# Early first-pass scores for block 0, the idle-time matmuls on the tensor engine around them, and the bias copies at the hand-over from project to attention

A Trainium2 kernel in raw Bass, reviewed for correctness before it was run.

## The reference

~~~python
import numpy as np
import jax
import jax.numpy as jnp
def _softmax(x, axis=-1):
    return jax.nn.softmax(x, axis=axis)
def _gelu(x):
    return jax.nn.gelu(x, approximate=True)
def _silu(x):
    return jax.nn.silu(x)
def _sigmoid(x):
    return jax.nn.sigmoid(x)
def _layernorm(x, axis=-1, eps=1e-05):
    m = jnp.mean(x, axis=axis, keepdims=True)
    v = jnp.var(x, axis=axis, keepdims=True)
    return (x - m) / jnp.sqrt(v + eps)
def _scatter_add(tgt, idx, src, axis=0):
    return tgt.at[idx].add(src)
def _segment_sum(src, seg, n):
    return jax.ops.segment_sum(src, seg, n)
kernel_name = 'mk_seq_postln_d1_jaxref_r4_68da40'
def setup_inputs(seed: int=0):
    np.random.seed(seed)
    _w = jnp.asarray
    def _L0_attn_setup():
        import jax, jax.numpy as jnp
        from jax import lax
        import numpy as np
        import math
        EMBED_DIM = 256
        NUM_HEADS = 16
        REDUCTION = 2
        key = jax.random.key(seed)
        ks = jax.random.split(key, 11)
        B, N, C = (2, 1024, EMBED_DIM)
        s = 1.0 / math.sqrt(C)
        return {'x': jax.random.normal(ks[0], (B, N, C), jnp.float32), 'q_w': jax.random.normal(ks[1], (C, C), jnp.float32) * s, 'q_b': jax.random.normal(ks[2], (C,), jnp.float32) * s, 'k_w': jax.random.normal(ks[3], (C, C), jnp.float32) * s, 'k_b': jax.random.normal(ks[4], (C,), jnp.float32) * s, 'v_w': jax.random.normal(ks[5], (C, C), jnp.float32) * s, 'v_b': jax.random.normal(ks[6], (C,), jnp.float32) * s, 'conv_w': jax.random.normal(ks[7], (C, 1, 3), jnp.float32) * 0.5, 'conv_b': jax.random.normal(ks[8], (C,), jnp.float32) * 0.1, 'out_w': jax.random.normal(ks[9], (C, C), jnp.float32) * s, 'out_b': jax.random.normal(ks[10], (C,), jnp.float32) * s}
    _L0_attn_in = _L0_attn_setup()
    def _L0_ffn_setup():
        import jax, jax.numpy as jnp
        import numpy as np
        B, S, H, F, G = (8, 512, 256, 1024, 128)
        EPS = 1e-05
        def _dequant(q, scales, g):
            K, N = q.shape
            w = (q.astype(jnp.float32) - 128.0).reshape(K // g, g, N) * scales[:, None, :]
            return w.reshape(K, N)
        key = jax.random.key(seed)
        ks = jax.random.split(key, 8)
        x = jax.random.normal(ks[0], (B, S, H), dtype=jnp.float32)
        ln_gamma = jnp.ones((H,), jnp.float32)
        ln_beta = jnp.zeros((H,), jnp.float32)
        fc1_q = jax.random.randint(ks[1], (H, F), 0, 64, dtype=jnp.int32)
        fc2_q = jax.random.randint(ks[2], (F, H), 0, 64, dtype=jnp.int32)
        fc1_scales = jax.random.uniform(ks[3], (H // G, F), jnp.float32) * 0.02 + 0.001
        fc2_scales = jax.random.uniform(ks[4], (F // G, H), jnp.float32) * 0.02 + 0.001
        fc1_bias = jax.random.normal(ks[5], (F,), jnp.float32) * 0.02
        fc2_bias = jax.random.normal(ks[6], (H,), jnp.float32) * 0.02
        return {'x': x, 'ln_gamma': ln_gamma, 'ln_beta': ln_beta, 'fc1_q': fc1_q, 'fc1_scales': fc1_scales, 'fc1_bias': fc1_bias, 'fc2_q': fc2_q, 'fc2_scales': fc2_scales, 'fc2_bias': fc2_bias}
    _L0_ffn_in = _L0_ffn_setup()
    _d = {'L0_attn_x': _L0_attn_in['x'], 'L0_attn_q_w': _L0_attn_in['q_w'], 'L0_attn_q_b': _L0_attn_in['q_b'], 'L0_attn_k_w': _L0_attn_in['k_w'], 'L0_attn_k_b': _L0_attn_in['k_b'], 'L0_attn_v_w': _L0_attn_in['v_w'], 'L0_attn_v_b': _L0_attn_in['v_b'], 'L0_attn_conv_w': _L0_attn_in['conv_w'], 'L0_attn_conv_b': _L0_attn_in['conv_b'], 'L0_attn_out_w': _L0_attn_in['out_w'], 'L0_attn_out_b': _L0_attn_in['out_b'], 'L0_ffn_ln_gamma': _L0_ffn_in['ln_gamma'], 'L0_ffn_ln_beta': _L0_ffn_in['ln_beta'], 'L0_ffn_fc1_q': _L0_ffn_in['fc1_q'], 'L0_ffn_fc1_scales': _L0_ffn_in['fc1_scales'], 'L0_ffn_fc1_bias': _L0_ffn_in['fc1_bias'], 'L0_ffn_fc2_q': _L0_ffn_in['fc2_q'], 'L0_ffn_fc2_scales': _L0_ffn_in['fc2_scales'], 'L0_ffn_fc2_bias': _L0_ffn_in['fc2_bias']}
    _x0 = _d['L0_attn_x']
    _d['L0_attn_x'] = jax.random.normal(jax.random.fold_in(jax.random.key(seed), 1), (8, 2048, 256), dtype=_x0.dtype)
    del _x0
    return _d
def reference(L0_attn_x, L0_attn_q_w, L0_attn_q_b, L0_attn_k_w, L0_attn_k_b, L0_attn_v_w, L0_attn_v_b, L0_attn_conv_w, L0_attn_conv_b, L0_attn_out_w, L0_attn_out_b, L0_ffn_ln_gamma, L0_ffn_ln_beta, L0_ffn_fc1_q, L0_ffn_fc1_scales, L0_ffn_fc1_bias, L0_ffn_fc2_q, L0_ffn_fc2_scales, L0_ffn_fc2_bias):
    def _L0_attn_ref(x, q_w, q_b, k_w, k_b, v_w, v_b, conv_w, conv_b, out_w, out_b):
        import jax, jax.numpy as jnp
        from jax import lax
        import numpy as np
        import math
        EMBED_DIM = 256
        NUM_HEADS = 16
        REDUCTION = 2
        B, N, C = x.shape
        H = NUM_HEADS
        D = C // H
        scale = 1.0 / math.sqrt(D)
        q = x @ q_w.T + q_b
        xd = jnp.transpose(x, (0, 2, 1))
        xd = lax.conv_general_dilated(xd, conv_w, window_strides=(REDUCTION,), padding=[(1, 1)], feature_group_count=C, dimension_numbers=('NCH', 'OIH', 'NCH'))
        xd = xd + conv_b[None, :, None]
        xd = jnp.transpose(xd, (0, 2, 1))
        k = xd @ k_w.T + k_b
        v = xd @ v_w.T + v_b
        Nk = k.shape[1]
        q = q.reshape(B, N, H, D).transpose(0, 2, 1, 3)
        k = k.reshape(B, Nk, H, D).transpose(0, 2, 1, 3)
        v = v.reshape(B, Nk, H, D).transpose(0, 2, 1, 3)
        att = jnp.einsum('bhnd,bhmd->bhnm', q, k) * scale
        att = jax.nn.softmax(att, axis=-1)
        out = jnp.einsum('bhnm,bhmd->bhnd', att, v)
        out = out.transpose(0, 2, 1, 3).reshape(B, N, C)
        return out @ out_w.T + out_b
    def _L0_ffn_ref(x, ln_gamma, ln_beta, fc1_q, fc1_scales, fc1_bias, fc2_q, fc2_scales, fc2_bias):
        import jax, jax.numpy as jnp
        import numpy as np
        B, S, H, F, G = (8, 512, 256, 1024, 128)
        EPS = 1e-05
        def _dequant(q, scales, g):
            K, N = q.shape
            w = (q.astype(jnp.float32) - 128.0).reshape(K // g, g, N) * scales[:, None, :]
            return w.reshape(K, N)
        residual = x
        mu = jnp.mean(x, axis=-1, keepdims=True)
        var = jnp.mean(jnp.square(x - mu), axis=-1, keepdims=True)
        h = (x - mu) * jax.lax.rsqrt(var + EPS) * ln_gamma + ln_beta
        hf = h.reshape(-1, H)
        w1 = _dequant(fc1_q, fc1_scales, G)
        y = hf @ w1 + fc1_bias
        y = jax.nn.silu(y)
        w2 = _dequant(fc2_q, fc2_scales, G)
        z = y @ w2 + fc2_bias
        return residual + 0.5 * z.reshape(residual.shape)
    x = L0_attn_x
    x = _layernorm(x + _L0_attn_ref(x, L0_attn_q_w, L0_attn_q_b, L0_attn_k_w, L0_attn_k_b, L0_attn_v_w, L0_attn_v_b, L0_attn_conv_w, L0_attn_conv_b, L0_attn_out_w, L0_attn_out_b), axis=-1)
    x = _layernorm(x + _L0_ffn_ref(x, L0_ffn_ln_gamma, L0_ffn_ln_beta, L0_ffn_fc1_q, L0_ffn_fc1_scales, L0_ffn_fc1_bias, L0_ffn_fc2_q, L0_ffn_fc2_scales, L0_ffn_fc2_bias), axis=-1)
    return x
_drawn_inputs = setup_inputs
def setup_inputs(seed=0):
    import zlib
    import numpy as np
    out = dict(_drawn_inputs(seed))
    spreads = {'L0_ffn_ln_gamma': (1.0, 0.2), 'L0_ffn_ln_beta': (0.0, 0.1)}
    factors = {'L0_attn_q_b': 26.569,
     'L0_attn_k_b': 200.0,
     'L0_attn_v_b': 3.293,
     'L0_attn_conv_b': 2.745,
     'L0_attn_out_b': 2.714,
     'L0_ffn_fc1_bias': 63.989,
     'L0_ffn_fc2_bias': 200.0}
    for name, (base, spread) in spreads.items():
        noise = np.random.default_rng([zlib.crc32(name.encode()), seed]).standard_normal(out[name].shape)
        drawn = base * np.exp(spread * noise) if base else spread * noise
        out[name] = jnp.asarray(drawn.astype(out[name].dtype))
    for name, factor in factors.items():
        out[name] = (out[name] * factor).astype(out[name].dtype)
    return out
~~~

## The kernel before

This version passed the check below.

Parts that the change does not touch are left out, as marked.

~~~python
from contextlib import ExitStack
import concourse.bass as bass
from concourse import mybir
F32 = mybir.dt.float32
F32R = mybir.dt.float32r
I32 = mybir.dt.int32
ALU = mybir.AluOpType
ACT = mybir.ActivationFunctionType
AX = mybir.AxisListType
P = 128
B, N, C = 8, 2048, 256
H, D = 16, 16
NK = N // 2
F = 1024
QB = 512
NB = B * N // QB
BPB = N // QB
CC = C // P
FC = F // P
TT = QB // P
KB = QB // 2
KT = NK // P
G = 4
HG = H // G
KROWS = 3 * D
HALF = P // 2
VC = 2 * D
DEN = NB * H // P
STEPS = G * KT
LEAD = 14
EARLY = 5
EPS = 1e-5
QB_C, KB_C, VB_C, CB_C, GA_C, BE_C, CW_C, B1_C = 0, 2, 4, 6, 8, 10, 12, 18
NCOLS = B1_C + FC
OB_R, B2_R, S1_R, S2_R = 0, C, 2 * C, 2 * C + CC * F
NROWS = S2_R + FC * C
def build_layer(nc, x, x_c, wq_t, wk_t, wv_t, wo_t, w1_q, w2_q, cols, rows, out):
    x_blk = x.rearrange("(n t p) c -> n p t c", t=TT, p=P)
    out_blk = out.rearrange("(n t p) c -> n p t c", t=TT, p=P)
    scratch = lambda name, shape: nc.dram_tensor(name, shape, F32, kind="Internal").ap()
    q_hi_d, q_lo_d = scratch("q_hi_d", [NB, C, QB]), scratch("q_lo_d", [NB, C, QB])
    k_hi_d, k_lo_d = scratch("k_hi_d", [B, C, NK]), scratch("k_lo_d", [B, C, NK])
    v_d = scratch("v_d", [B, P, G, KT * HG * D])
    x_cols = x_c.rearrange("b (c p) n -> b p c n", p=P)
    o_d = scratch("o_d", [NB, H, VC, QB])
    rden_d = scratch("rden_d", [NB, H, QB])
    all_dens = o_d.rearrange("n h c t -> (n h) c t")[:, D, :].rearrange("(k p) t -> k p t", p=P)
    all_rdens = rden_d.rearrange("n h t -> (n h) t").rearrange("(k p) t -> k p t", p=P)
    with ExitStack() as whole:
        keep = lambda name, shape, dt=F32: whole.enter_context(nc.sbuf_tensor(name, shape, dt))
        col = keep("col", [P, NCOLS])
        ident = keep("ident", [P, P])
# ... lines 53 to 55 left out
        b1 = keep("b1", [P, FC])
        ob = keep("ob", [P, TT, C])
        b2_half = keep("b2_half", [P, TT, C])
        qb_scaled = keep("qb_scaled", [P, CC])
        minus_half = keep("minus_half", [P, TT])
        with ExitStack() as until_finish:
            room = lambda name, shape, dt=F32: until_finish.enter_context(nc.sbuf_tensor(name, shape, dt, side="right"))
            q_s = [room(f"q_s{g}", [P, 2, QB], F32R) for g in range(G)]
            k_s = [room(f"k_s{g}", [P, 2, NK], F32R) for g in range(G)]
            v_s = [room(f"v_s{g}", [P, KT, HG, VC]) for g in range(G)]
            q_loaded = [until_finish.enter_context(nc.semaphore(f"q_loaded{g}")) for g in range(G)]
            kv_loaded = [until_finish.enter_context(nc.semaphore(f"kv_loaded{g}")) for g in range(G)]
            w_int, w_s = room("w_int", [P, CC, F], I32), room("w_s", [P, CC, F])
            w1_f = room("w1_f", [P, CC, F])
            first_ps = [until_finish.enter_context(nc.psum_tensor(f"first_ps{i}", [P, 2, NK // 2], F32)) for i in range(2)]
            half_max = [room(f"half_max{i}", [P, 2, 2 * TT, 2]) for i in range(2)]
            first_mm, first_used = (until_finish.enter_context(nc.semaphore(n)) for n in ("first_mm", "first_used"))
            w_loaded = until_finish.enter_context(nc.semaphore("w_loaded"))
            with ExitStack() as until_attention:
                wq, wk, wv = (until_attention.enter_context(nc.sbuf_tensor(n, [P, CC, C], F32, side="right")) for n in ("wq", "wk", "wv"))
                project(nc, locals())
            two = range(2)
            mark = lambda name: whole.enter_context(nc.semaphore(name))
# ... lines 79 to 92 left out
def stage(nc):
    ctx = ExitStack()
    sb = lambda name, shape, dt=F32: ctx.enter_context(nc.sbuf_tensor(name, shape, dt))
    ps = lambda name, shape: ctx.enter_context(nc.psum_tensor(name, shape, F32))
    sem = lambda name: ctx.enter_context(nc.semaphore(name))
    return ctx, sb, ps, sem
def load_q(sp, e, n, g):
    for h in range(2):
        for r, src in enumerate((e["q_hi_d"], e["q_hi_d"], e["q_lo_d"])):
            heads = src[n][g * HG * D:(g + 1) * HG * D, :].rearrange("(a h d) t -> h d a t", h=2, d=D)
            at = h * HALF + r * D
            sp.dma_start(e["q_s"][g][at:at + D, :, :].bitcast(F32), heads[h]).then_inc(e["q_loaded"][g], 16)
def load_kv(sp, e, b, g):
    for h in range(2):
        for r, src in enumerate((e["k_hi_d"], e["k_lo_d"], e["k_hi_d"])):
            heads = src[b][g * HG * D:(g + 1) * HG * D, :].rearrange("(a h d) t -> h d a t", h=2, d=D)
            at = h * HALF + r * D
            sp.dma_start(e["k_s"][g][at:at + D, :, :].bitcast(F32), heads[h]).then_inc(e["kv_loaded"][g], 16)
    vs = e["v_d"][b][:, g, :].rearrange("p (a d) -> p a d", d=D)
    sp.dma_start(e["v_s"][g][:, :, :, :].rearrange("p t h c -> p (t h) c")[:, :, 0:D], vs).then_inc(e["kv_loaded"][g], 16)
# ... lines 113 to 122 left out
def load_w1(pool, e):
    pool.dma_start(e["w_int"][:, :, :], e["w1_q"].rearrange("(a p) n -> p a n", p=P)).then_inc(e["w_loaded"], 16)
    for c in range(CC):
        scales = e["rows"][:, S1_R + c * F:S1_R + (c + 1) * F]
        pool.dma_start(e["w_s"][:, c, :], scales.to_broadcast([P, F])).then_inc(e["w_loaded"], 16)
def load_w2(pool, e):
    pool.dma_start(e["w_int"][:, :, :].rearrange("p c n -> p (c n)").rearrange("p (a n) -> p a n", n=C),
                 e["w2_q"].rearrange("(a p) n -> p a n", p=P)).then_inc(e["w_loaded"], 16)
    for c in range(CC):
        scales = e["rows"][:, S2_R + c * F:S2_R + (c + 1) * F]
        pool.dma_start(e["w_s"][:, c, :], scales.to_broadcast([P, F])).then_inc(e["w_loaded"], 16)
def project(nc, e):
    x_cols, col, wq, wk, wv, qb_scaled, v_s = (e[k] for k in ("x_cols", "col", "wq", "wk", "wv", "qb_scaled", "v_s"))
# ... lines 136 to 140 left out
    with ctx:
# ... lines 142 to 168 left out
        ST = 5 * 16
        CU = 2 * CC
# ... lines 171 to 178 left out
        def _(sp):
# ... lines 180 to 208 left out
            for j in range(1, BPB):
                load(0, j)
            sp.dma_start(row[:, :], e["rows"][:, 0:S1_R]).then_inc(ob_loaded, 16)
            sp.dma_start(wo[:, :, :], by_row(e["wo_t"])).then_inc(ob_loaded, 16)
            with sp.Fori(0, B - 1) as b:
# ... lines 214 to 233 left out
            for i in two:
                sp.wait_ge(stored[i], 1 + ST * NB // 2)
        @block.tensor
        def _(pe):
            def products(b, j):
                m, i = BPB * b + j, j % 2
                pe.wait_ge(x_loaded[j], 16 * (b + 1))
                for h in range(CC):
                    pe.wait_ge(q_up, CC * m + h + 1)
                    for c in range(CC):
                        last = pe.matmul(q_ps[h][:, :], wq[:, c, h * P:(h + 1) * P], x_t[j][:, c, :],
                                         start=c == 0, stop=c == CC - 1)
                    last.then_inc(q_mm, 1)
                pe.wait_ge(conv_up, 1 + CU * m + CU)
                pe.wait_ge(k_up, 1 + CC * m)
                for h in range(CC):
                    for c in range(CC):
                        last = pe.matmul(k_ps[:, h, :], wk[:, c, h * P:(h + 1) * P], conv[i][:, c, :],
                                         start=c == 0, stop=c == CC - 1)
                last.then_inc(k_mm, 1)
                pe.wait_ge(v_up, 3 + 2 * m)
                for t in range(KB // P):
                    for c in range(CC):
                        last = pe.matmul(v_ps[:, t, :], conv[i][:, c, t * P:(t + 1) * P], wv[:, c, :],
                                         start=c == 0, stop=c == CC - 1)
                last.then_inc(v_mm, 1)
            pe.wait_ge(wqkv_loaded, 3 * 16)
            each_block(pe, products)
            def bias_rows():
                pe.wait_ge(consts, 3)
                pe.wait_ge(ob_loaded, 2 * 16)
                pe.wait_ge(vb_up, CC)
                pe.wait_ge(q_up, CC * NB + CC)
                pe.matmul(bias_ps[:, 1, :], half[:, :], row[:, B2_R:B2_R + C], start=True, stop=True).then_inc(bias_up, 1)
                for c in range(CC):
                    pe.matmul(bias_ps[:, 0, :], vb_wide[:, c, :], wo[:, c, :], start=c == 0, stop=False)
                pe.matmul(bias_ps[:, 0, :], ones[0:1, :], row[:, OB_R:OB_R + C], start=False, stop=True).then_inc(bias_up, 1)
            pe.wait_ge(q_loaded[0], 6 * 16)
            pe.wait_ge(kv_loaded[0], 7 * 16)
            for part in range(EARLY):
                t, a = part // 2, part % 2
                for keys in two:
                    if part > 0:
                        pe.wait_ge(first_used, 2 * (part - 1) + keys + 1)
                    for h in two:
                        at = slice(h * HALF, h * HALF + KROWS)
                        last = pe.matmul(first_ps[keys][:, h, :], q_s[0][at, a, t * P:(t + 1) * P],
                                         k_s[0][at, a, keys * 512:(keys + 1) * 512], start=True, stop=True)
                    last.then_inc(first_mm, 1)
                if part == 0:
                    bias_rows()
            pe.sem_inc(first_used, 2)
        @block.scalar
        def _(act):
            def products_out(b, j):
                m, i = BPB * b + j, j % 2
                act.wait_ge(lo_up, 1 + 2 * m)
                for h in range(CC):
                    act.wait_ge(q_mm, 1 + CC * m + h + 1 + CC)
                    nc.scalar.activation(q_f[i][:, h, :], q_ps[h][:, :], ACT.Identity,
                                         bias=qb_scaled[:, h:h + 1], scale=float(D) ** -0.5).then_inc(q_up, 1)
                act.wait_ge(k_mm, m + 1)
                for h in range(CC):
                    nc.scalar.activation(k_f[i][:, h, :], k_ps[:, h, :], ACT.Identity,
                                         bias=col[:, KB_C + h:KB_C + h + 1]).then_inc(k_up, 1)
                act.wait_ge(stored[i], 1 + BPB * ST // 2 * b + ST * (j // 2))
                act.wait_ge(v_mm, 1 + m + 2)
                nc.scalar.activation(v_f[i][:, :, :, :].rearrange("p g t x -> p t g x"),
                                     v_ps[:, :, :].rearrange("p t (g x) -> p t g x", g=G), ACT.Copy).then_inc(v_up, 2)
            act.sem_inc(q_up, CC)
            act.wait_ge(qb_up, 1)
            each_block(act, products_out)
        @block.vector
        def _(dve):
            def convolve(b, j):
                m, i = BPB * b + j, j % 2
                dve.wait_ge(conv_up, 1 + CU * m)
                dve.wait_ge(v_mm, 1 + m)
                dve.wait_ge(x_loaded[j], 16 * (b + 1))
                w = lambda c, k: col[:, CW_C + 3 * c + k:CW_C + 3 * c + k + 1]
                for c in range(CC):
                    dve.tensor_scalar(acc[0][:, c, :], x_t[j][:, c, 0:QB:2], w(c, 1), col[:, CB_C + c:CB_C + c + 1],
                                      ALU.mult, ALU.add).then_inc(acc_up, 1)
                for c in range(CC):
                    dve.wait_ge(acc_up, 2 * CC * m + c + 1)
                    dve.scalar_tensor_tensor(out=acc[1][:, c, :], in0=x_t[j][:, c, 1:QB:2], scalar=w(c, 2),
                                             in1=acc[0][:, c, :], op0=ALU.mult, op1=ALU.add).then_inc(acc_up, 1)
                for c in range(CC):
                    dve.wait_ge(acc_up, 2 * CC * m + CC + c + 1)
                    dve.scalar_tensor_tensor(out=conv[i][:, c, 1:KB], in0=x_t[j][:, c, 1:QB - 1:2], scalar=w(c, 0),
                                             in1=acc[1][:, c, 1:KB], op0=ALU.mult, op1=ALU.add).then_inc(conv_up, 1)
                    if j == 0:
                        dve.tensor_copy(conv[i][:, c, 0:1], acc[1][:, c, 0:1]).then_inc(conv_up, 1)
                    else:
# ... lines 328 to 330 left out
            def upper_halves(b, j):
# ... lines 332 to 334 left out
                dve.tensor_copy(q_hi[i][:, :, :], q_f[i][:, :, :]).then_inc(hi_up, 1)
                dve.wait_ge(k_up, 1 + CC * m + CC)
                dve.tensor_copy(k_hi[i][:, :, :], k_f[i][:, :, :]).then_inc(hi_up, 1)
            for g in range(G):
                dve.memset(v_s[g][:, :, :, :], 1.0).then_inc(ones_up, 1)
            dve.wait_ge(col_loaded, 16)
            dve.tensor_scalar(qb_scaled[:, :], col[:, QB_C:QB_C + CC], float(D) ** -0.5, None, ALU.mult).then_inc(qb_up, 1)
            dve.wait_ge(consts, 3)
            for c in range(CC):
                dve.tensor_scalar(vb_wide[:, c, :], ones[:, :], col[:, VB_C + c:VB_C + c + 1], None,
                                  ALU.mult).then_inc(vb_up, 1)
            convolve(0, 0)
            with dve.Fori(0, B - 1) as b:
                for j in range(BPB):
                    convolve(b + (j + 1) // BPB, (j + 1) % BPB)
                    upper_halves(b, j)
            for j in range(BPB):
                if j + 1 < BPB:
                    convolve(B - 1, j + 1)
                upper_halves(B - 1, j)
            for part in range(EARLY):
                t, a = part // 2, part % 2
                for keys in two:
                    dve.wait_ge(first_mm, 2 * part + keys + 1)
                    dve.reduce_max(half_max[0][:, :, a * TT + t, keys], first_ps[keys][:, :, :], AX.X).then_inc(first_used, 1)
            dve.wait_ge(bias_up, 2)
            dve.tensor_copy(b2_half[:, :, :], bias_ps[:, 1, :].unsqueeze(1).to_broadcast([P, TT, C]))
            dve.tensor_copy(ob[:, :, :], bias_ps[:, 0, :].unsqueeze(1).to_broadcast([P, TT, C]))
        @block.gpsimd
        def _(pool):
            pool.memset(ones[:, :], 1.0).then_inc(consts, 1)
            pool.memset(half[:, :], 0.5).then_inc(consts, 1)
            pool.memset(minus_half[:, :], -0.5).then_inc(consts, 1)
            pool.memset(ident[:, :], 0.0).then_inc(masked, 1)
            pool.wait_ge(masked, 1)
            pool.affine_select(out=ident[:, :], in_=ident[:, :], compare_op=ALU.not_equal, fill=1.0, base=0,
                               pattern=[[-1, P]], channel_multiplier=1).then_inc(masked, 1)
            pool.wait_ge(masked, 2)
            for g in range(G):
                for h in range(2):
                    pool.memset(k_s[g][h * HALF + 2 * D:(h + 1) * HALF, :, :].bitcast(F32), 1.0).then_inc(masked, 1)
            pool.wait_ge(masked, 2 + 2 * G)
            with pool.Fori(0, B) as b:
                for j in range(BPB):
                    m, i = BPB * b + j, j % 2
                    pool.wait_ge(stored[i], 1 + BPB * ST // 2 * b + ST * (j // 2))
                    pool.wait_ge(hi_up, 2 * m + 1)
                    pool.tensor_tensor(q_lo[i][:, :, :], q_f[i][:, :, :], q_hi[i][:, :, :].bitcast(F32),
                                       ALU.subtract).then_inc(lo_up, 1)
# ... lines 384 to 386 left out
def attention(nc, e):
    o_d, all_dens, all_rdens, ident, q_s, k_s, v_s, q_loaded, kv_loaded = (
        e[k] for k in ("o_d", "all_dens", "all_rdens", "ident", "q_s", "k_s", "v_s", "q_loaded", "kv_loaded"))
    x_res, num, rden, r1, x1, hid, h_hi, h_lo, shift, stats, mv, var_e, rstd, wo, ob, b2_half, minus_half = (
        e[k] for k in ("x_res", "num", "rden", "r1", "x1", "hid", "h_hi", "h_lo", "shift", "stats", "mv", "var_e", "rstd",
                       "wo", "ob", "b2_half", "minus_half"))
    in_loaded, st, pw, shifted, attn_up, xob_up, proj_mm, r1_up, x1_up, x1b_up, hid_up, ht_mm, hhi_up, hlo_up = (
        e[k] for k in ("in_loaded", "st", "pw", "shifted", "attn_up", "xob_up", "proj_mm", "r1_up", "x1_up", "x1b_up",
                       "hid_up", "ht_mm", "hhi_up", "hlo_up"))
    col, b1, w_int, w_s, w1_f, w_loaded = (e[k] for k in ("col", "b1", "w_int", "w_s", "w1_f", "w_loaded"))
    w1_hi, w1_lo, w2_hi, w2_lo = (e[k] for k in ("w1_hi", "w1_lo", "w2_hi", "w2_lo"))
    first_ps, half_max, first_mm, first_used = (e[k] for k in ("first_ps", "half_max", "first_mm", "first_used"))
    ctx, sb, ps, sem = stage(nc)
    with ctx:
        two, groups = range(2), range(G)
        RING = 3
        DEEP = 3
        probs = [sb(f"probs{i}", [P, HG, QB]) for i in range(DEEP)]
        SQ = 32
        neg_max = [sb(f"neg_max{i}", [P, SQ], F32R) for i in two]
        max_row = [sb(f"max_row{i}", [P, SQ]) for i in two]
        o_sb = [sb("o_sb0", [P, QB])[:, :], hid[:, 0:QB // C, :].rearrange("p a c -> p (a c)")]
        dens = [w_s[:, k // 2, k % 2 * QB:(k % 2 + 1) * QB] for k in range(DEN - 1)]
        score_ps = [ps(f"score_ps{i}", [P, QB]) for i in range(RING)]
        pv_ps = ps("pv_ps", [P, QB])
        m_loaded = [sem(f"m_loaded{g}") for g in groups]
        o_stored = [sem(f"o_stored{i}") for i in two]
        maxed, blank, row_up = (sem(n) for n in ("maxed", "neg_max_blank", "row_up"))
        scored, exped, pv_done, o_up = (sem(n) for n in ("scored", "exped", "pv_done", "o_up"))
        den_loaded, rden_up, rden_stored = sem("early_den_loaded"), sem("early_rden_up"), sem("early_rden_stored")
        begun = sem("sp_begun2")
        w_up, w_used, b1_mm, b1_up = sem("w_up"), sem("w_used"), sem("b1_mm"), sem("b1_up")
        QL, KVL, ML, OS = 6 * 16, 7 * 16, 2 * (P // SQ) * 16, 16
        half_rows = range(2)
        LD = (1 + 2 * CC) * 16
        ROWS_AT = STEPS - 7
        warm = sb("warm", [P, 1])
        FIRSTS = 2 * STEPS * NB
        TURN = (2 * KT - 1 - LEAD) % KT
        CUT = (QB * 5 // 8, QB * 3 // 8)
        def bank(k):
            return score_ps[k % RING]
        block = ctx.enter_context(nc.Block())
        @block.sync
        def _(sp):
# ... lines 432 to 440 left out
            def one_block(n, refill, next_kv):
                for g in groups:
                    if refill and next_kv is None:
                        sp.wait_ge(scored, 4 * (STEPS * n + KT * (g + 1)))
                        sp.wait_ge(begun, 1)
                        load_q(sp, e, n + 1, g)
                    elif refill:
                        sp.wait_ge(pv_done, STEPS * n + KT * (g + 1) + DEEP)
                        sp.wait_ge(begun, 1)
                        load_kv(sp, e, next_kv, g)
# ... lines 451 to 493 left out
            for i in two:
                sp.wait_ge(o_stored[i], 1 + OS * NB * G // 2)
        @block.tensor
        def _(pe):
            def first(n, part, u):
# ... lines 499 to 506 left out
                if h == 0:
                    pe.wait_ge(first_used, 2 * (STEPS * n + part) + keys + 1)
                at = slice(h * HALF, h * HALF + KROWS)
                done = pe.matmul(first_ps[keys][:, h, :], q_s[g][at, a, t * P:(t + 1) * P],
                                 k_s[g][at, a, keys * 512:(keys + 1) * 512], start=True, stop=True)
                if h == 1:
                    done.then_inc(first_mm, 1)
            def score(n, s, u):
                n, s = (n + 1, s - STEPS) if s >= STEPS else (n, s)
                g, t, a, h = s // KT, s % KT, u // 2, u % 2
# ... lines 517 to 521 left out
                pe.matmul(bank(k)[:, :], k_s[g][at, a, t * P:(t + 1) * P],
                          q_s[g][at, a, :], start=True, stop=True).then_inc(scored, 1)
            def weigh(n, s, part):
                g, t = s // KT, s % KT
                k = STEPS * n + s
                if part == 0:
                    if t == 0:
                        pe.wait_ge(o_up, 1 + G * n + g)
                    pe.wait_ge(exped, 4 * (k + 1) + RING)
                queries = slice(0, CUT[s % 2]) if part == 0 else slice(CUT[s % 2], QB)
                for h in range(HG):
                    last = pe.matmul(pv_ps[h * VC:(h + 1) * VC, queries], v_s[g][:, t, h, :], probs[k % DEEP][:, h, queries],
                                     start=t == 0 and part == 0, stop=t == KT - 1, skip_group_check=True)
                if part == 1:
                    last.then_inc(pv_done, 1)
            def again(s, keys):
                if s == STEPS - LEAD and keys == 0:
                    pe.wait_ge(first_used, FIRSTS + 2)
                for h in range(2):
                    at = slice(h * HALF, h * HALF + KROWS)
                    pe.matmul(first_ps[1][:, h, :], q_s[G - 1][at, 0, 0:P], k_s[G - 1][at, 0, keys * 512:(keys + 1) * 512],
                              start=True, stop=True)
            def first_rows(t):
                if t == 0:
                    pe.wait_ge(attn_up, 1)
                    pe.wait_ge(first_used, FIRSTS + 1)
                for c in range(CC):
                    last = pe.matmul(first_ps[0][:, t // 2, t % 2 * C:(t % 2 + 1) * C], num[0][:, c, t * P:(t + 1) * P],
# ... lines 550 to 552 left out
            def hidden_bias():
                pe.wait_ge(w_used, 1)
                pe.wait_ge(first_used, FIRSTS + 2)
                for f in range(FC):
                    for c in range(CC):
# ... lines 558 to 567 left out
            def firsts(n, s, keys, more):
                if more or s + LEAD < STEPS:
                    first(n, s + LEAD, 2 * keys)
                    first(n, s + LEAD, 2 * keys + 1)
                else:
                    again(s, keys)
            def two_steps(n, s, more):
                follow = more or s + 2 < STEPS
                score(n, s + 1, 1)
                score(n, s + 1, 2)
                weigh(n, s, 0)
                firsts(n, s, 0, more)
                score(n, s + 1, 3)
                if follow:
                    score(n, s + 2, 0)
                firsts(n, s, 1, more)
                if follow:
                    score(n, s + 2, 1)
                weigh(n, s, 1)
                weigh(n, s + 1, 0)
                if follow:
                    score(n, s + 2, 2)
                    score(n, s + 2, 3)
                firsts(n, s + 1, 0, more)
                weigh(n, s + 1, 1)
                if follow:
                    score(n, s + 3, 0)
                firsts(n, s + 1, 1, more)
            def one_block(n, more):
                for s in range(0, STEPS, 2):
                    two_steps(n, s, more)
                    for r in (s, s + 1):
                        if not more and ROWS_AT <= r < ROWS_AT + TT:
                            first_rows(r - ROWS_AT)
            pe.sem_inc(exped, RING)
            for part in range(EARLY, LEAD):
                for u in range(4):
                    first(0, part, u)
            for k in range(HG + 1):
                score(0, k // HG, k % HG)
            for n in range(NB):
                one_block(n, n < NB - 1)
            hidden_bias()
            first_hidden()
        @block.scalar
        def _(act):
            def exps(n, s):
                n, s = (n + 1, 0) if s == STEPS else (n, s)
                k = STEPS * n + s
                act.wait_ge(pv_done, k + 1)
                for u in range(HG):
                    act.wait_ge(scored, 4 * k + u + 1)
                    nc.scalar.activation(probs[k % DEEP][:, u, :], bank(4 * k + u)[:, :], ACT.Exp).then_inc(exped, 1)
            def one_block(n, more):
                for s in range(STEPS):
                    if more or s + 1 < STEPS:
                        exps(n, s + 1)
                    if s % KT == KT - 1:
                        g = s // KT
                        act.wait_ge(o_stored[g % 2], 1 + OS * 2 * n + OS * (g // 2))
                        act.wait_ge(pv_done, STEPS * n + s + 1 + DEEP)
                        nc.scalar.activation(o_sb[g % 2][:, :], pv_ps[:, :], ACT.Copy).then_inc(o_up, 1)
            act.sem_inc(pv_done, DEEP)
            exps(0, 0)
            for n in range(NB):
                one_block(n, n < NB - 1)
            act.wait_ge(shifted[1], 1)
            act.wait_ge(o_stored[1], 1 + OS * NB * G // 2)
            for t in range(TT):
                nc.scalar.activation(hid[:, t, :], x1[:, t, :], ACT.Identity, bias=shift[1][:, t:t + 1],
                                     scale=rstd[1][:, t:t + 1]).then_inc(hid_up, 1)
            for c in range(CC):
                act.wait_ge(ht_mm, 1 + c + 1)
                nc.scalar.activation(h_hi[:, c, :], first_ps[1][:, c, :], ACT.Copy).then_inc(hhi_up, 1)
            nc.scalar.activation(warm[:, :], ident[:, 0:1], ACT.Silu)
        @block.vector
        def _(dve):
            def maxima(n, part):
                g, r = part // KT % G, part % KT
                t, a = r // 2, r % 2
                for keys in half_rows:
                    dve.wait_ge(first_mm, 2 * (STEPS * n + part) + keys + 1)
                    dve.reduce_max(half_max[g % 2][:, :, a * TT + t, keys], first_ps[keys][:, :, :], AX.X)\
                        .then_inc(first_used, 1)
                if r == KT - 1:
                    dve.wait_ge(first_used, 2 * (STEPS * n + part + 1) + 2)
                    halves = half_max[g % 2][:, :, :, :].rearrange("p h c k -> p (h c) k")
                    dve.tensor_reduce(neg_max[g % 2][:, 0:TT * HG], halves, AX.X, ALU.max, negate=True)\
                        .then_inc(maxed, 1)
            def rows(n, s):
                g = (s - TURN) // KT + 1
                n, g = (n + 1, 0) if g == G else (n, g)
                slot, full = (g - 2, n + 1) if g >= 2 else (g + 2, n)
                dve.wait_ge(m_loaded[slot], 1 + ML * full)
                dve.wait_ge(maxed, G * n + g + 1)
                dve.transpose(max_row[g % 2][:, :], neg_max[g % 2][:, :].bitcast(F32)).then_inc(row_up, 1)
            def first_statistics(k, src):
                for t in range(TT):
                    dve.bn_stats(stats[k][:, t, :], src[:, t, :]).then_inc(st[k], 1)
                dve.drain()
                for t in range(TT):
                    dve.bn_aggr(mv[k][:, t, :], stats[k][:, t, :]).then_inc(st[k], 1)
                dve.wait_ge(st[k], 2 * TT)
                dve.tensor_scalar(var_e[k][:, :], mv[k][:, :, 1], EPS, None, ALU.add).then_inc(st[k], 1)
            def one_block(n, more):
                for s in range(STEPS):
                    if more or s + LEAD < STEPS:
                        maxima(n, s + LEAD)
                    if s % KT == TURN and (more or s + KT < STEPS):
                        rows(n, s)
            for i in two:
                dve.memset(neg_max[i][:, :].bitcast(F32), 0.0).then_inc(blank, 1)
            dve.wait_ge(blank, 2)
            for part in range(EARLY, LEAD):
                maxima(0, part)
                if part - LEAD == TURN - KT:
                    rows(0, part - LEAD)
            with dve.Fori(0, NB - 1) as n:
                one_block(n, True)
            one_block(NB - 1, False)
            dve.wait_ge(den_loaded, 16 * (DEN - 1))
            for k in range(DEN - 1):
                dve.reciprocal(dens[k][:, :], dens[k][:, :]).then_inc(rden_up, 1)
            dve.wait_ge(xob_up, 1)
            for a in two:
                dve.wait_ge(proj_mm, a + 1)
                dve.tensor_tensor(r1[:, 2 * a:2 * a + 2, :], first_ps[0][:, a, :].rearrange("p (t c) -> p t c", c=C),
                                  x_res[0][:, 2 * a:2 * a + 2, :], ALU.add).then_inc(r1_up, 1)
            dve.wait_ge(r1_up, 1 + 2)
            first_statistics(0, r1)
            dve.wait_ge(pw[0], 1)
            for t in range(TT):
                dve.tensor_scalar(x1[:, t, :], r1[:, t, :], mv[0][:, t, 0:1], rstd[0][:, t:t + 1],
                                  ALU.subtract, ALU.mult).then_inc(x1_up, 1)
            dve.wait_ge(x1_up, TT)
            first_statistics(1, x1)
            dve.wait_ge(pw[1], 1)
            dve.scalar_tensor_tensor(out=shift[1][:, :], in0=mv[1][:, :, 0], scalar=-1.0, in1=rstd[1][:, :],
# ... lines 706 to 713 left out
        def _(pool):
            pool.wait_ge(scored, 4 * STEPS)
            load_w1(pool, e)
            pool.wait_ge(w_loaded, 3 * 16)
# ... lines 718 to 722 left out
            for c in range(CC):
                pool.wait_ge(w_up, CC + c + 1)
                pool.tensor_tensor(w_s[:, c, :], w1_f[:, c, :], col[:, GA_C + c:GA_C + c + 1].to_broadcast([P, F]),
                                   ALU.mult).then_inc(w_up, 1)
            for c in range(CC):
# ... lines 728 to 734 left out
            FH = FC // CC
# ... lines 736 to 747 left out
            for c in range(CC):
                pool.wait_ge(w_up, 7 * CC + c + 1)
                half = slice(c * FH, (c + 1) * FH)
                pool.tensor_tensor(w2_lo[:, half, :].rearrange("p a n -> p (a n)"), w_s[:, c, :],
                                   w2_hi[:, half, :].rearrange("p a n -> p (a n)").bitcast(F32), ALU.subtract).then_inc(w_up, 1)
            for j in two:
                pool.wait_ge(in_loaded[j], LD)
                pool.tensor_tensor(num[j][:, :, :], num[j][:, :, :], rden[j][:, :, :], ALU.mult).then_inc(attn_up, 1)
                pool.tensor_tensor(x_res[j][:, :, :], x_res[j][:, :, :], ob[:, :, :], ALU.add).then_inc(xob_up, 1)
            for k in two:
                pool.wait_ge(st[k], 2 * TT + 1)
                pool.tensor_tensor(rstd[k][:, :], var_e[k][:, :], minus_half[:, :], ALU.pow).then_inc(pw[k], 1)
            pool.wait_ge(x1_up, TT)
            pool.tensor_tensor(e["x1_b2_0"][:, :, :], x1[:, :, :], b2_half[:, :, :], ALU.add).then_inc(x1b_up, 1)
def finish(nc, e):
    x_blk, out_blk, o_d, rden_d, all_dens, all_rdens, ident, wo = (
# ... lines 764 to 772 left out
    with ctx:
        two = range(2)
        RING = FC
        UNROLL = 4
# ... lines 777 to 793 left out
        LD = (1 + 2 * CC) * 16
        SN = 2 * TT + 1
        LAST = NB + 1
        TURNS = (NB - 4) // UNROLL
# ... lines 798 to 817 left out
        def _(sp):
# ... lines 819 to 838 left out
            for j in two:
                sp.wait_ge(out_stored[j], 1 + 16 * NB // 2)
        @block.tensor
        def _(pe):
# ... lines 843 to 868 left out
            def fc2(n, j, part):
                if part == 0:
                    pe.wait_ge(alo_up, FC * n + FC + RING)
                    pe.wait_ge(r3_up, 1 + 2 * n)
                t, half = part // 2, part % 2
# ... lines 874 to 895 left out
        @block.scalar
        def _(act):
            def hidden_hi(n):
                act.wait_ge(fc1_mm, 1 + FC * n)
                for c in range(CC):
                    act.wait_ge(ht_mm, 1 + CC * n + c + 1)
                    nc.scalar.activation(h_hi[:, c, :], ht_ps[c][:, :], ACT.Copy).then_inc(hhi_up, 1)
            def silu(n, f):
                act.wait_ge(alo_up, FC * n + f + 1)
                act.wait_ge(fc1_mm, 1 + FC * n + f + 1)
                nc.scalar.activation(act_f[f % RING][:, :], fc1_ps[f % 2][:, :], ACT.Silu,
                                     bias=b1[:, f:f + 1]).then_inc(act_up, 1)
            def normalise(n, k, src, dst, up):
                act.wait_ge(shifted[k], n + 1)
                for t in range(TT):
                    nc.scalar.activation(dst[:, t, :], src[:, t, :], ACT.Identity, bias=shift[k][:, t:t + 1],
                                         scale=rstd[k][:, t:t + 1]).then_inc(up, 1)
            def body(r):
                n = r.n
                for f in range(FC):
                    if r.has(0):
                        silu(n, f)
                    if f == 2 and r.has(-2):
                        act.wait_ge(out_stored[r.buf(-2)], 1 + 16 * r.pair(-2))
                        normalise(n - 2, 2, r3, y_out[r.buf(-2)], y_up)
                    if f == 4 and r.has(1):
                        act.wait_ge(ht_mm, 1 + CC * n + CC)
                        normalise(n + 1, 1, x1, hid, hid_up)
                if r.has(1):
# ... lines 925 to 929 left out
        def _(dve):
# ... lines 931 to 966 left out
            def upper(n, j, f):
                if f == 0:
                    dve.wait_ge(fc2_mm, 2 * n + 1)
                dve.wait_ge(act_up, FC * n + f + 3)
                dve.tensor_copy(a_hi[j][:, f, :], act_f[f % RING][:, :]).then_inc(ahi_up, 1)
            def body(r):
                n = r.n
# ... lines 974 to 1010 left out
        def _(pool):
# ... lines 1012 to 1018 left out
            def body(r):
# ... lines 1020 to 1036 left out
                if r.has(2):
                    pool.tensor_tensor(x_in[j][:, :, :], x_in[j][:, :, :], ob[:, :, :], ALU.add).then_inc(xob_up, 1)
                tile(5)
                if r.has(1):
# ... lines 1041 to 1046 left out
def kernel(L0_attn_x, L0_attn_q_w, L0_attn_q_b, L0_attn_k_w, L0_attn_k_b, L0_attn_v_w, L0_attn_v_b, L0_attn_conv_w,
# ... lines 1048 to 1070 left out
    args = {k: nc.dram_tensor(k + "_in", v.shape, mybir.dt.from_np(v.dtype), kind="ExternalInput").ap()
            for k, v in arrays.items()}
    out = nc.dram_tensor("y_out_d", (B * N, C), F32, kind="ExternalOutput").ap()
# ... lines 1074 to 1077 left out
~~~

## The change

The projection stage now computes all eight first-pass score parts of head group 0 for block 0, so attention can form that group's negated row maxima and send them out at once. While the tensor engine would wait for the vector engine's maxima, it repeats throw-away matmuls into PSUM banks that hold nothing live, so that its clock stays up. The two bias-row copies move from the vector engine to the scalar engine, which is idle by then. The first three scores of block 0 are issued one part earlier.

~~~diff
--- before.py
+++ after.py
@@ -27,9 +27,9 @@
 VC = 2 * D
 DEN = NB * H // P
 STEPS = G * KT
 LEAD = 14
-EARLY = 5
+EARLY = 8
 EPS = 1e-5
 QB_C, KB_C, VB_C, CB_C, GA_C, BE_C, CW_C, B1_C = 0, 2, 4, 6, 8, 10, 12, 18
 NCOLS = B1_C + FC
 OB_R, B2_R, S1_R, S2_R = 0, C, 2 * C, 2 * C + CC * F
@@ -267,10 +267,16 @@
                 pe.matmul(bias_ps[:, 1, :], half[:, :], row[:, B2_R:B2_R + C], start=True, stop=True).then_inc(bias_up, 1)
                 for c in range(CC):
                     pe.matmul(bias_ps[:, 0, :], vb_wide[:, c, :], wo[:, c, :], start=c == 0, stop=False)
                 pe.matmul(bias_ps[:, 0, :], ones[0:1, :], row[:, OB_R:OB_R + C], start=False, stop=True).then_inc(bias_up, 1)
+            def repeated(times):
+                for _ in range(times):
+                    for h, to in enumerate((q_ps[1][:, :], k_ps[:, :, :].rearrange("p c n -> p (c n)"))):
+                        at = slice(h * HALF, h * HALF + KROWS)
+                        pe.matmul(to, q_s[0][at, 0, 0:P], k_s[0][at, 0, 0:QB], start=True, stop=True)
             pe.wait_ge(q_loaded[0], 6 * 16)
             pe.wait_ge(kv_loaded[0], 7 * 16)
+            pe.wait_ge(k_up, 1 + CC * NB)
             for part in range(EARLY):
                 t, a = part // 2, part % 2
                 for keys in two:
                     if part > 0:
@@ -279,10 +285,14 @@
                         at = slice(h * HALF, h * HALF + KROWS)
                         last = pe.matmul(first_ps[keys][:, h, :], q_s[0][at, a, t * P:(t + 1) * P],
                                          k_s[0][at, a, keys * 512:(keys + 1) * 512], start=True, stop=True)
                     last.then_inc(first_mm, 1)
+                    if part > 0:
+                        repeated(3)
                 if part == 0:
                     bias_rows()
+                    repeated(14)
+            repeated(8)
             pe.sem_inc(first_used, 2)
         @block.scalar
         def _(act):
             def products_out(b, j):
@@ -302,8 +312,11 @@
                                      v_ps[:, :, :].rearrange("p t (g x) -> p t g x", g=G), ACT.Copy).then_inc(v_up, 2)
             act.sem_inc(q_up, CC)
             act.wait_ge(qb_up, 1)
             each_block(act, products_out)
+            act.wait_ge(bias_up, 2)
+            nc.scalar.activation(b2_half[:, :, :], bias_ps[:, 1, :].unsqueeze(1).to_broadcast([P, TT, C]), ACT.Copy)
+            nc.scalar.activation(ob[:, :, :], bias_ps[:, 0, :].unsqueeze(1).to_broadcast([P, TT, C]), ACT.Copy)
         @block.vector
         def _(dve):
             def convolve(b, j):
                 m, i = BPB * b + j, j % 2
@@ -356,11 +369,8 @@
                 t, a = part // 2, part % 2
                 for keys in two:
                     dve.wait_ge(first_mm, 2 * part + keys + 1)
                     dve.reduce_max(half_max[0][:, :, a * TT + t, keys], first_ps[keys][:, :, :], AX.X).then_inc(first_used, 1)
-            dve.wait_ge(bias_up, 2)
-            dve.tensor_copy(b2_half[:, :, :], bias_ps[:, 1, :].unsqueeze(1).to_broadcast([P, TT, C]))
-            dve.tensor_copy(ob[:, :, :], bias_ps[:, 0, :].unsqueeze(1).to_broadcast([P, TT, C]))
         @block.gpsimd
         def _(pool):
             pool.memset(ones[:, :], 1.0).then_inc(consts, 1)
             pool.memset(half[:, :], 0.5).then_inc(consts, 1)
@@ -599,12 +609,22 @@
                     for r in (s, s + 1):
                         if not more and ROWS_AT <= r < ROWS_AT + TT:
                             first_rows(r - ROWS_AT)
             pe.sem_inc(exped, RING)
+            def repeated(times):
+                for _ in range(times):
+                    for h in range(2):
+                        at = slice(h * HALF, h * HALF + KROWS)
+                        pe.matmul(score_ps[1 + h][:, :], q_s[0][at, 0, 0:P], k_s[0][at, 0, 0:QB], start=True, stop=True)
             for part in range(EARLY, LEAD):
                 for u in range(4):
                     first(0, part, u)
-            for k in range(HG + 1):
+                    if u % 2 == 1 and part < LEAD - 1:
+                        repeated(3)
+                if part == LEAD - 2:
+                    for k in range(RING):
+                        score(0, 0, k)
+            for k in range(RING, HG + 1):
                 score(0, k // HG, k % HG)
             for n in range(NB):
                 one_block(n, n < NB - 1)
             hidden_bias()
@@ -649,12 +669,15 @@
                     dve.wait_ge(first_mm, 2 * (STEPS * n + part) + keys + 1)
                     dve.reduce_max(half_max[g % 2][:, :, a * TT + t, keys], first_ps[keys][:, :, :], AX.X)\
                         .then_inc(first_used, 1)
                 if r == KT - 1:
-                    dve.wait_ge(first_used, 2 * (STEPS * n + part + 1) + 2)
-                    halves = half_max[g % 2][:, :, :, :].rearrange("p h c k -> p (h c) k")
-                    dve.tensor_reduce(neg_max[g % 2][:, 0:TT * HG], halves, AX.X, ALU.max, negate=True)\
-                        .then_inc(maxed, 1)
+                    negated(n, part)
+            def negated(n, part):
+                g = part // KT % G
+                dve.wait_ge(first_used, 2 * (STEPS * n + part + 1) + 2)
+                halves = half_max[g % 2][:, :, :, :].rearrange("p h c k -> p (h c) k")
+                dve.tensor_reduce(neg_max[g % 2][:, 0:TT * HG], halves, AX.X, ALU.max, negate=True)\
+                    .then_inc(maxed, 1)
             def rows(n, s):
                 g = (s - TURN) // KT + 1
                 n, g = (n + 1, 0) if g == G else (n, g)
                 slot, full = (g - 2, n + 1) if g >= 2 else (g + 2, n)
@@ -677,12 +700,12 @@
                         rows(n, s)
             for i in two:
                 dve.memset(neg_max[i][:, :].bitcast(F32), 0.0).then_inc(blank, 1)
             dve.wait_ge(blank, 2)
+            negated(0, KT - 1)
+            rows(0, TURN - KT)
             for part in range(EARLY, LEAD):
                 maxima(0, part)
-                if part - LEAD == TURN - KT:
-                    rows(0, part - LEAD)
             with dve.Fori(0, NB - 1) as n:
                 one_block(n, True)
             one_block(NB - 1, False)
             dve.wait_ge(den_loaded, 16 * (DEN - 1))
~~~

## The check

The check is the build for the chip, then a run in the instruction-level simulator with its race detector on. The run must end, and the outputs must be finite and agree with the reference within bounds. The ways it can end:

A. it passes
B. a data race: two accesses to the same memory (SBUF, PSUM or DRAM) that nothing orders, a PSUM bank conflict among them
C. a semaphore race: a wait that different increments can meet, or an increment or clear that is not ordered with a wait and can change what the wait sees
D. deadlock or hang: instructions wait on each other for ever, whether the build finds the cycle, the simulator stops, or the run times out
E. NaN or inf turns up in an output or on the way
F. wrong values: finite, but they differ from the reference by more than the check allows
G. a read of memory that was never written or still holds another tile's data, or an access out of bounds
H. the build refuses the kernel: no space, an operand or instruction that the hardware rules do not allow, or a check of the builder such as low-precision accumulation
I. the chip stops the program with an error

## The review, before the run

**Counts across the stage boundary.** With `EARLY = 8`, the project stage raises `first_mm` 16 times and the vector engine raises `first_used` 16 times. `pe.sem_inc(first_used, 2)` makes that 18.
- `negated(0, KT - 1)` waits for `2 * (0 + 7 + 1) + 2` = 18, which is exactly reachable, and only when every increment has arrived.
- `first(0, 8, ...)` waits for 17 and 18, and `maxima(0, 8)` waits for `first_mm` at 17 and 18. All fit.
- Inside project the largest wait is 2·6+2 = 14, made before the engine's own increment.

**Maxima and rows.** The old loop met `r == KT - 1` only at part 7, and `part - LEAD == TURN - KT` (−7, as TURN is 1) also only at part 7. Both now run explicitly before parts 8 to 13.
- `rows(0, -7)` gives g = 0, slot 2, and a wait of 1 on `m_loaded[2]`, as before.
- The order of `maxed` and `row_up` is unchanged.
- `negated` follows the wait on `blank`, so the memset cannot overwrite it. The closure is bound before any call.

**Throw-away matmuls in project.** They write `q_ps[1]` and `k_ps`.
- The last reader of `k_ps` is the scalar engine. `pe.wait_ge(k_up, 1 + CC * NB)` is 65, the same final value the vector engine waits for in the last block.
- The last reader of `q_ps[1]` is covered by `pe.wait_ge(q_up, CC * NB + CC)` = 66 in `bias_rows`, which precedes `repeated(14)`.
- Operands were loaded under `q_loaded[0]` and `kv_loaded[0]`. Shapes are [48,128] and [48,512] into one full bank.
- The two row halves go to different banks, as the PSUM page of the Trainium skill requires of row tiles. That holds where nothing orders the two, as here: the page leaves their synchronization to software.

**Least trusted place: where `bias_ps` lives.** `first_ps` takes four banks, `q_ps` two, `k_ps` and `v_ps` one each, eight in all, so `bias_ps` must alias one.
- The old code waited only on `q_up` before writing it, so it cannot be `k_ps` or `v_ps`.
- If it were `q_ps[1]`, `repeated` would overwrite it while the scalar engine copies it.
- The choice of `q_ps[1]` plus a bank that needed a new wait points to `q_ps[0]` holding the biases. The defining line is not shown.

**Bias copies on the scalar engine.** `act.wait_ge(bias_up, 2)` matches the two increments. The copies carry no increment, but neither did the vector version. The end of the block must already order all engines, because project's SBUF and PSUM are handed to attention there. Copy of fp32 from PSUM is exact, and the step-0 middle dimension was already used on this source.

**Throw-away matmuls in attention.** They write `score_ps[1]` and `score_ps[2]` for parts 8 to 12 only.
- `part < LEAD - 1` excludes part 13, and the early scores come after part 12's last `repeated(3)`. No live score is overwritten.
- Scores 0 to 2, then 3 and 4, are the old five in the same order.
- They read rows 0–47 and 64–111 of `q_s[0]`, while the maxima go into other partitions of that tensor. `again` already reads `q_s[G - 1]` in this way in the last block.
- Reuse of `q_s[0]` by `load_q` waits on `scored`, which later matmuls of the same in-order engine raise.
- Same-engine rewrites of a bank have the precedent of `again`.

**Deadlock.** Scores 0 to 2 now wait for `m_loaded[0]` before part 13 is issued. That row needs only `negated` and `rows`, which the vector engine runs before waiting on any new part, plus the DMA. Part 13 then waits on maxima of part 12, whose matmuls are already done. There is no cycle.

**Numerics and uninitialised reads.** All discarded products are finite, every one uses `start=True, stop=True`, and no accumulation group is open in those banks. The moved maxima read `half_max[0]` fully written for columns 0–7.

Chances: A 0.86, B 0.06, C 0.02, D 0.02, E 0.005, F 0.015, G 0.01, H 0.01, I 0.00.
Forecast: A.

## The result

The version failed with a data race.

~~~text
PsumBankConflict: PSUM bank conflict (core 0): PE WRITE(score_ps1) and the earlier PE WRITE(score_ps1) both use PSUM bank 5, partitions 0-31, and nothing orders them: the earlier instruction is PE instruction #627 and engine PE is only synchronized with PE instructions through #606. PSUM collision: two Tensor Engine matmuls from different row tiles (stationary operands at SBUF partitions 0 and 64, tiling mode 64x128) write the same PSUM bank quadrant (partitions 0-127 and 0-127) without ordering. The PE array runs different row tiles of one tiling mode concurrently; on trn2 this is NRT error 1004 (PSUM_COLLISION) at 4 or more fp32 columns per matmul and silently wrong sums at 1-2 columns. Order the two with a semaphore wait, or put them on different banks. (neuron-cc's scheduler fences such pairs, in a pass concourse does not run; Tile serializes the accesses to each PSUM bank.)
Prior Instruction I-2455 :  PE Matmult out=[dt.float32@score_ps1_set:[[512, 128], [1, 512]]] in=[dt.float32r@k_s0_set:[[2048, 48], [1, 512]], dt.float32r@q_s0_set:[[1024, 48], [1, 128]]] start_tensor_calc=True stop_tensor_calc=True tile_size=(64, 128) tile_position=(0, 0) 
Current Instruction I-2461 :  PE Matmult wait:S[exped]>=2 out=[dt.float32@score_ps1_set:[[512, 128], [1, 512]]] in=[dt.float32r@q_s0_set+65536:[[1024, 49], [1, 512]], dt.float32r@k_s0_set+131072:[[2048, 49], [1, 128]]] start_tensor_calc=True stop_tensor_calc=True tile_size=(64, 128) tile_position=(64, 0)  update:S[scored]++1
~~~

## The repair

A later version passed the same check. Against the failing version:

~~~diff
--- before.py
+++ after.py
@@ -608,19 +608,19 @@
                     two_steps(n, s, more)
                     for r in (s, s + 1):
                         if not more and ROWS_AT <= r < ROWS_AT + TT:
                             first_rows(r - ROWS_AT)
             pe.sem_inc(exped, RING)
             def repeated(times):
                 for _ in range(times):
                     for h in range(2):
                         at = slice(h * HALF, h * HALF + KROWS)
-                        pe.matmul(score_ps[1 + h][:, :], q_s[0][at, 0, 0:P], k_s[0][at, 0, 0:QB], start=True, stop=True)
+                        pe.matmul(score_ps[h][:, :], q_s[0][at, 0, 0:P], k_s[0][at, 0, 0:QB], start=True, stop=True)
             for part in range(EARLY, LEAD):
                 for u in range(4):
                     first(0, part, u)
                     if u % 2 == 1 and part < LEAD - 1:
                         repeated(3)
                 if part == LEAD - 2:
                     for k in range(RING):
                         score(0, 0, k)
             for k in range(RING, HG + 1):
~~~

## Why

**The fault.** Two streams of matmuls write the score banks from opposite row halves of the PE array, and no wait orders the one after the other.

`repeated` in attention has this line:

`pe.matmul(score_ps[1 + h][:, :], q_s[0][at, 0, 0:P], k_s[0][at, 0, 0:QB], start=True, stop=True)`

With `at = slice(h * HALF, h * HALF + KROWS)`, h = 0 reads partitions from 0 and writes `score_ps[1]`. h = 1 reads partitions from 64 and writes `score_ps[2]`.

`score` sets `g, t, a, h = s // KT, s % KT, u // 2, u % 2` and writes `bank(k)`, which is `score_ps[k % RING]` with `RING = 3`. For the three early scores, `score(0, 0, k)`, this gives:

| score | row half | bank | last throw-away writer of the bank |
|---|---|---|---|
| u = 0 | 0 | `score_ps[0]` | none |
| u = 1 | 64 | `score_ps[1]` | row half 0 |
| u = 2 | 0 | `score_ps[2]` | row half 64 |

The score with u = 1 is therefore the first mismatch, and it is what the tool names. The earlier matmul is at `tile_position=(0, 0)` with 48 rows, from `repeated`. The current one is at `tile_position=(64, 0)`, with `k_s0_set+131072`, which is 64 rows of 2048. It waits for `S[exped]>=2` and updates `scored`. The score with u = 2 has the same mismatch, but the run stopped before it.

**Why nothing orders them.** `exped` was raised by 3 through `pe.sem_inc(exped, RING)`, by PE itself and before any `repeated` of this stage. A wait for 2 is met by that credit, so it proves nothing about a later matmul. The waits in `first` on `first_used` vouch for PE only up to the first-pass matmul whose maxima were taken, because the vector engine waits on `first_mm`, which `repeated` does not raise. The last `repeated(3)` of part 12 has no such wait between it and the scores. The tool says that PE is synchronized through #606, while the earlier matmul is #627.

The scores themselves also change row half within a bank, since 3 is odd: k and k + 3 share a bank with opposite halves. From k = 3 on, the credit no longer suffices. An `exped` value above 3 comes only from the scalar engine's Exp, which follows a completed score.

**The repair.** `score_ps[h]` replaces `score_ps[1 + h]`. Now row half 0 writes `score_ps[0]` and row half 64 writes `score_ps[1]`, the same halves that the scores u = 0 and u = 1 use there. `score_ps[2]` gets no throw-away matmul. The next change of half in bank 0 is k = 3. The printed wait of 2 for k = 1 suggests a wait of 4 there, which needs the Exp of score 0, and score 0 follows every `repeated` on PE.

This is a cure, because no unordered pair of opposite halves is left in these banks. The diff holds nothing else. `EARLY = 8`, `negated`, the bias copies, the project-stage `repeated` and the earlier place of the scores all stayed in the version that passed, so they are not the cause.

**Not settled.** Which trip of `repeated` issued I-2455 is not shown, nor which wait gave #606. The wait line inside `score` is left out, so the value for k = 3 is inferred.

## On a chip

The PSUM page measured that two TensorE writes from different row tiles of one tiling mode into one bank and quadrant raise error 1004 at four or more columns per matmul, and each of these writes has 512, so an overlap would be real harm. Whether this pair would overlap in time is not shown: by the code, score 0 runs on row half 0 between the last throw-away matmul there and score 1.

## The review in hindsight

The review knew the rule. For the project stage it wrote: "The two row halves go to different banks, as the PSUM page of the Trainium skill requires of row tiles." That check looks only inside one call of `repeated`. It was not made between `repeated` and the scores in attention.

There the review asked of the score banks whether values are lost, "No live score is overwritten", and closed the bank question with "Same-engine rewrites of a bank have the precedent of `again`." The precedent does not carry over. `again` writes `first_ps[1][:, h, :]`, and `first` writes `first_ps[keys][:, h, :]`, so between these two functions each bank meets the same row half. In `repeated` against `score` the half differs.

Four printed lines point to it: `score_ps[1 + h]`, `u // 2, u % 2` in `score`, `return score_ps[k % RING]`, and `bank(4 * k + u)` in `exps`, which gives the bank of each score. Listing bank and half for u = 0, 1, 2 gives the mismatch at once. Asking next which wait lies between them leads to `pe.sem_inc(exped, RING)`, a credit that PE gives itself.

The place named as least trusted, the bank of `bias_ps`, stayed unchanged in the version that passed.

## What to carry to other kernels

When matmuls with fewer than 128 rows are added, list for each PSUM bank the row tile of every writer in turn, across all the functions that write it and not only within one. One in-order engine is not enough where the row tile changes within one tiling mode on one PSUM bank and quadrant: the PSUM page leaves the ordering of different row tiles on one bank to software. A semaphore credit given in advance orders nothing issued after it, so the first trips round a ring need their own check.
